# A change to a kernel

A Trainium2 kernel in raw Bass. Each change is traced through the code before it is run; then its result is given, and at the end why.

## The inputs

From the reference program:

~~~python
kernel_name = 'mk_cond_resid_d2_seqx_r4_60e2be'
~~~

The reference program's inputs, by name, type and shape:

~~~text
x: float32 [128, 64, 256]
condB_tauraws: float32 [128]
cond_256: float32 [128, 64]
condB_bn2: float32 [128]
cond_1024: float32 [128, 256]
itok_B_0_8: int32 [128]
L0_cond_tau_ctx: float32 []
L0_cond_Wg: float32 [256, 512]
L0_cond_bg: float32 [256]
L0_cond_Wn1: float32 [64, 256]
L0_cond_bn1: float32 [64]
L0_cond_Wsoma: float32 [256, 256]
L0_cond_bsoma: float32 [256]
L0_cond_Wtemp: float32 [256, 256]
L0_cond_btemp: float32 [256]
L0_cond_Wout: float32 [256, 256]
L0_cond_gamma: float32 [256]
L0_cond_beta: float32 [256]
L1_cond_W1: float32 [10, 256, 64]
L1_cond_b1: float32 [10, 64]
L1_cond_W2: float32 [10, 64, 256]
L1_cond_b2: float32 [10, 256]
L1_cond_gamma: float32 [10, 256]
L1_cond_beta: float32 [10, 256]
~~~

## The kernel

This version passes the check below. Parts that the changes do not touch are left out, as marked.

~~~python
from contextlib import ExitStack
import concourse.bass as bass
from concourse import mybir
F32 = mybir.dt.float32
F32R = mybir.dt.float32r
I32 = mybir.dt.int32
ALU = mybir.AluOpType
ACT = mybir.ActivationFunctionType
AX = mybir.AxisListType
P = 128
B, T, E, D = 128, 64, 256, 128
H = 64
L = 16
NK = T // L
SEQ = 8
TOK = SEQ * T
TILES = B // SEQ
# ... lines 18 to 23 stand in the diff
    def __init__(self, n, par, half, act_before, dve_before, phases=None, heavy=True, tail=True, front=True):
        self.n, self.par, self.heavy, self.tail, self.front = n, par, heavy, tail, front
        self.tail_loads = half + par
        a, v = [], []
# ... lines 28 to 63 stand in the diff
    def act(self, name, k=0):
        return self.a0 + self.a_order.index((name, k))
    def dve(self, name, k=0):
        return self.v0 + self.v_order.index((name, k))
# ... lines 68 to 75 left out
FILL = Pass(-1, 1, -1, 0, 0, heavy=False, tail=False)
FIRST = Pass(0, 0, 0, FILL.next_act(), FILL.next_dve(), tail=False)
SECOND = FULL = Pass(1, 1, 0, FIRST.next_act(), FIRST.next_dve())
FULL_ACT, FULL_DVE = len(FULL.a_order), len(FULL.v_order)
assert 2 * FULL_ACT % RING == 0 and 2 * FULL_DVE % RING == 0
def loop_pass(j, u):
    a, v = SECOND.next_act() + FULL_ACT * u, SECOND.next_dve() + FULL_DVE * u
    return Pass(2 * j + u + 2, u, j + 1, 2 * FULL_ACT * j + a, 2 * FULL_DVE * j + v, (a % RING, v % RING))
LOOPS = (TILES - 4) // 2
# ... lines 85 to 95 stand in the diff
    return (e * (LAGS - 1) + j - 1) % PRODS
PRODS = 4
def build(nc, xT_d, x_d, tau_d, wn2T_d, bn2_d, blend_d, ids_d, tauc_d, wgT_d, bg_d, wn1T_d, bn1_d,
          wsT_d, bs_d, wtT_d, bt_d, woT_d, gamma_d, beta_d, w1_d, b1_d, w2_d, rows_d, out_d):
    NL = w1_d.shape[0]
    ctx = ExitStack()
    with ctx:
        def sb(name, shape, dt=F32):
            return ctx.enter_context(nc.sbuf_tensor(name, shape, dt))
# ... lines 105 to 110 stand in the diff
        wgc = sb("wgc", [P, EH, E])
        wn2 = sb("wn2", [H, D])
        wt = sb("wt", [P, EH, E])
        wo = sb("wo", [P, EH, E])
# ... lines 115 to 118 left out
        taud = cols[:, 9:10]
        alpha = sb("alpha", [P, 2])
        gam0 = sb("gam0", [P, E])
        bet0 = sb("bet0", [P, E])
# ... lines 123 to 132 stand in the diff
        lang_i = sb("lang_i", [NL, 1], I32)
        lang = sb("lang", [NL, 1])
        idf = sb("idf", [NL, B])
        onehot = sb("onehot", [NL, B])
# ... lines 137 to 142 left out
        minus_half = sb("minus_half", [P, PAIRS])
        xT = sb("xT", [P, EH, TOK])
        xs = sb("xs", [P, 2, EH, TOK], F32R)
        xn = sb("xn", [P, PAIRS, E])
        rows = sb("rows", [P, PAIRS, 3, E])
        w1 = sb("w1", [P, PAIRS, EH, 2 * H])
        w2 = sb("w2", [P, PAIRS, E])
        ctxT = sb("ctxT", [P, EH, TOK])
        h1 = sb("h1", [H, TOK])
        soma = [sb(f"soma{i}", [P, EH, TOK]) for i in range(2)]
        g = [sb(f"g{i}", [P, EH, SEQ, T]) for i in range(2)]
# ... lines 154 to 170 stand in the diff
        gs = gate
        yT = gs
        hid = sb("hid", [P, PAIRS, P])
        stats = sb("stats", [P, PAIRS, 6])
        mv = sb("mv", [P, PAIRS, 2])
        ve = sb("ve", [P, PAIRS])
        rstd = sb("rstd", [P, PAIRS])
        stats2 = sb("stats2", [P, PAIRS, 6])
# ... lines 179 to 181 left out
        abank = [ctx.enter_context(nc.psum_tensor(f"abank{i}", [P, 512], F32)) for i in range(RING)]
        vbank = [ctx.enter_context(nc.psum_tensor(f"vbank{i}", [P, 512], F32)) for i in range(RING)]
        act_filled = sem("act_filled")
        act_taken = sem("act_taken")
        dve_filled = sem("dve_filled")
        dve_taken = sem("dve_taken")
        const_loaded = sem("const_loaded")
        ids_loaded = sem("ids_loaded")
        pool_const = sem("pool_const")
        dve_const = sem("dve_const")
        act_const = sem("act_const")
        pe_const = sem("pe_const")
        xT_loaded = sem("xT_loaded")
        xn_loaded = sem("xn_loaded")
        rows_loaded = sem("rows_loaded")
        w1_loaded = sem("w1_loaded")
        w2_loaded = sem("w2_loaded")
        xs_high = sem("xs_high")
# ... lines 200 to 205 stand in the diff
        mod_ready = sem("mod_ready")
        lags_added = sem("lags_added")
        xbeta_ready = sem("xbeta_ready")
        stats_done = sem("stats_done")
        rstd_ready = sem("rstd_ready")
        y_ready = sem("y_ready")
        yb_ready = sem("yb_ready")
        stats2_done = sem("stats2_done")
        rstd2_ready = sem("rstd2_ready")
        out_ready = sem("out_ready")
        stored = sem("stored")
        LAG_ADDS = 2 * (2 * (LAGS - 2) + 1)
        def by_chunk_step(ap):
# ... lines 219 to 224 stand in the diff
            return dram[bass.ds(n * TOK, TOK), :].rearrange("(p t) c -> t p c", p=PAIRS)
        block = ctx.enter_context(nc.Block())
        CONST_LOADS = 23
        @block.sync
        def _(sp):
# ... lines 230 to 232 left out
            def load_adapters(n):
                for q in range(SEQ):
                    lang_q = sp.value_load(ids[0:1, bass.ds(n * SEQ + q, 1)], min_val=0, max_val=NL - 1)
                    half = slice((q % 2) * T, (q % 2 + 1) * T)
# ... lines 237 to 288 left out
        def _(pe):
            def fill_act(use):
                if not isinstance(use, int) or use >= RING:
                    pe.wait_ge(act_taken, use - (RING - 1))
            def fill_dve(use):
                if not isinstance(use, int) or use >= RING:
                    pe.wait_ge(dve_taken, use - (RING - 1))
            def a_bank(s, name, k=0):
                return s.act_bank(abank, name, k)
            def v_bank(s, name, k=0):
                return s.dve_bank(vbank, name, k)
            def dense(bank, w, srcs, e, stop=True):
                for i, (k, src) in enumerate(srcs):
                    last = pe.matmul(bank[:], w[:, k, e * P:(e + 1) * P], src,
                                     start=(i == 0), stop=stop and i == len(srcs) - 1)
                return last
            def split_matmul(out, w, x, start=True, stop=True):
                for i, (a, b) in enumerate(((0, 1), (1, 0), (0, 0))):
                    last = pe.matmul(out, w(a), x(b), start=start and i == 0, stop=stop and i == 2)
                return last
            def split_dense(bank, w, e, width=P, m=P, start=True):
                for k in range(EH):
                    last = split_matmul(bank[0:m, :], lambda a: w[:, a, k, e * P:e * P + width], lambda a: xs[:, a, k, :],
                                        start and k == 0, k == EH - 1)
                return last
            def lag_bank(s, e, j):
                name = f"lag{e}"
                fill_dve(s.dve(name, j))
                bank = v_bank(s, name, j)[:].rearrange("c (b t) -> c b t", b=SEQ)
                m = mod[s.par]
                last = split_matmul(bank[:, :, NK * j:T], lambda a: lagw[:, a, j, e * P:(e + 1) * P],
                                    lambda a: mods[s.par][:, a, :, 0:NK * (L - j)])
                if 0 < j < L // 2:
                    last = pe.matmul(bank[:, :, 0:NK * j], lagw_far[:, L - j - LAGS, e * P:(e + 1) * P], m[:, :, 0:NK * j],
                                     start=True, stop=True)
                last.then_inc(dve_filled, 1)
            def front_gate(s, e):
# ... lines 326 to 328 left out
                split_dense(a_bank(s, "wg", e), wgx, e, start=False).then_inc(act_filled, 1)
            def front_n1(s):
                pe.wait_ge(xs_high, s.n + 2)
                pe.wait_ge(xs_low, s.n + 2)
                fill_act(s.act("n1"))
                split_dense(a_bank(s, "n1"), wn1, 0, H, H).then_inc(act_filled, 1)
            def front_soma(s, e):
                fill_act(s.act("soma", e))
                split_dense(a_bank(s, "soma", e), ws, e).then_inc(act_filled, 1)
            def front_mod(s):
# ... lines 339 to 362 stand in the diff
                    fill_act(s.act("temp", e))
                    src = temporal[1 - s.par]
                    dense(a_bank(s, "temp", e), wt, [(k, src[:, k, :, :].rearrange("c b t -> c (b t)")) for k in range(EH)], e)\
                        .then_inc(act_filled, 1)
            def tail_out(s):
                pe.wait_ge(gs_ready, EH * s.n)
                for h in range(2):
                    fill_dve(s.dve("out", h))
                    for i in range(2):
                        p = 2 * h + i
                        for k in range(EH):
                            last = pe.matmul(v_bank(s, "out", h)[:, i * E:(i + 1) * E], gs[:, k, p * P:(p + 1) * P],
                                             wo[:, k, :], start=(k == 0), stop=(k == EH - 1))
                    last.then_inc(dve_filled, 1)
            def tail_yT(s):
                pe.wait_ge(y_ready, PAIRS * s.n)
                for e in range(EH):
                    fill_act(s.act("yT", e))
                    for p in range(PAIRS):
                        last = pe.transpose(a_bank(s, "yT", e)[:, p * P:(p + 1) * P], y[:, p, e * P:(e + 1) * P], ident[:])
                    last.then_inc(act_filled, 1)
            def tail_w1(s):
                pe.wait_ge(act_taken, s.act("yT", 1) + 1)
                pe.wait_ge(w1_loaded, 16 * SEQ * s.n)
                fill_act(s.act("w1"))
                for p in range(PAIRS):
                    for k in range(EH):
                        last = pe.matmul(a_bank(s, "w1")[:, p * P:(p + 1) * P], w1[:, p, k, :],
                                         yT[:, k, p * P:(p + 1) * P], start=(k == 0), stop=(k == EH - 1))
                last.then_inc(act_filled, 1)
            def tail_w2(s, h):
                if h == 0:
                    pe.wait_ge(act_taken, s.act("w1") + 1)
                    pe.wait_ge(w2_loaded, 16 * SEQ * s.n)
                fill_dve(s.dve("w2", h))
                for i in range(2):
                    p = 2 * h + i
# ... lines 400 to 425 stand in the diff
                    if s.heavy:
                        for j in range(j0, j1):
                            lag_bank(s, e, j)
                if s.heavy:
# ... lines 430 to 435 stand in the diff
                lags(0, 3, 5)
                if s.tail:
# ... lines 438 to 488 stand in the diff
                pe.transpose(abank[3][:, e * P:(e + 1) * P], soma[0][:, e, 0:P], ident[:]).then_inc(pe_const, 1)
            pe.wait_ge(dve_const, DVE_ALL)
            pe.wait_ge(act_const, ACT_SPLIT)
            pe.wait_ge(pool_const, POOL_SPLIT)
            one_pass(FILL)
            one_pass(FIRST)
# ... lines 495 to 502 left out
        def _(act):
            def a_bank(s, name, k=0):
                return s.act_bank(abank, name, k)
# ... lines 506 to 529 left out
            def front_mod(s):
# ... lines 531 to 533 left out
                act.activation(by_chunk_step(flat(mod[1 - s.par])), in_time(a_bank(s, "n2")[:]), ACT.Sigmoid, bias=bn2c)\
                    .then_inc(act_taken, 1)
            def mod_high(s):
                act.wait_ge(mod_ready, s.n + 2)
                act.activation(mods[1 - s.par][:, 0, :, :], mod[1 - s.par][:], ACT.Copy).then_inc(mods_high, 1)
            def x_high(s):
                act.wait_ge(xT_loaded, 16 * (s.n + 2))
                act.activation(xs[:, 0, :, :], xT[:], ACT.Copy).then_inc(xs_high, 1)
            def adapter_hidden(s):
                m = s.n - 1
                act.wait_ge(dve_filled, s.v0)
                act.wait_ge(act_filled, s.act("w1") + 1)
                for p in range(PAIRS):
                    for b in range(2):
                        half = slice(b * H, (b + 1) * H)
                        i = act.activation(hid[half, p, b * T:(b + 1) * T],
# ... lines 550 to 578 stand in the diff
                    y_turned(s)
                if s.tail:
                    adapter_hidden(s)
                if s.front:
                    front_mod(s)
# ... lines 584 to 602 stand in the diff
                act.activation(soma[1][:, e, 0:P], abank[0][:, e * P:(e + 1) * P], ACT.Exp, bias=smax[:, e:e + 1],
                               accum_out=ssum[:, e:e + 1]).then_inc(act_const, 1)
            act.wait_ge(dve_const, DVE_ALL)
            act.activation(lagw[:, 0, 0, :], bw, ACT.Copy).then_inc(act_const, 1)
            act.activation(lagw[:, 0, 1:LAGS, :], lagw_raw, ACT.Copy).then_inc(act_const, 1)
            act.wait_ge(pool_const, POOL_ALL)
# ... lines 609 to 618 left out
        def _(pool):
# ... lines 620 to 635 left out
            def add_lags(s, e, j0, j1):
                base = LAG_ADDS * s.n
                dst, t0 = temporal[s.par], e * (LAG_ADDS // 2)
                for j in range(max(j0, 1), j1):
                    slot = prod[:, prod_slot(e, j), :].rearrange("c (b t) -> c b t", b=SEQ)
                    pool.wait_ge(dve_taken, s.dve(f"lag{e}", j) + 1)
                    parts = [(dst[:, e, :, NK * j:T], slot[:, :, NK * j:T])]
                    if j < L // 2:
                        parts.append((dst[:, e, :, NK * (L - j):T], slot[:, :, 0:NK * j]))
                    for i, (to, frm) in enumerate(parts):
                        done = t0 + 2 * (j - 1) + i
                        if j > 1 or i or e:
                            pool.wait_ge(lags_added, base + done)
                        pool.tensor_tensor(to, to, frm, ALU.add).then_inc(lags_added, 1)
# ... lines 650 to 655 left out
            def y_sums(s):
                m = s.n - 1
                r = rows
                pool.wait_ge(rows_loaded, 16 * SEQ * s.n)
                pool.wait_ge(y_ready, PAIRS * s.n)
                pool.tensor_tensor(r[:, :, 0, :], y[:], r[:, :, 0, :], ALU.add).then_inc(yb_ready, 1)
                pool.tensor_tensor(r[:, :, 2, :], y[:], r[:, :, 2, :], ALU.add).then_inc(yb_ready, 1)
            def one_pass(s):
                if s.front:
                    x_low(s)
                if s.heavy:
                    add_lags(s, 0, 0, 5)
                if s.tail:
                    x_plus_beta(s)
                    rstds(s, ve, rstd, stats_done, 5, rstd_ready)
                if s.heavy:
                    add_lags(s, 0, 5, LAGS)
# ... lines 673 to 692 stand in the diff
            pool.wait_ge(act_const, ACT_SPLIT)
            rest(lagw[:, 1, 0, :], bw, lagw[:, 0, 0, :], pool_const)
            rest(lagw[:, 1, 1:LAGS, :], lagw_raw, lagw[:, 0, 1:LAGS, :], pool_const)
            pool.wait_ge(pool_const, POOL_SPLIT)
            one_pass(FILL)
            one_pass(FIRST)
# ... lines 699 to 706 left out
        def _(dve):
            def v_bank(s, name, k=0):
                return s.dve_bank(vbank, name, k)
# ... lines 710 to 714 left out
            def lag_products(s, e, j0, j1):
                for j in range(j0, j1):
                    name = f"lag{e}"
                    dve.wait_ge(dve_filled, s.dve(name, j) + 1)
                    bank = v_bank(s, name, j)[:].rearrange("c (b t) -> c b t", b=SEQ)
                    if j == 0:
                        to = temporal[s.par][:, e, :, :]
                    else:
                        to = prod[:, prod_slot(e, j), :].rearrange("c (b t) -> c b t", b=SEQ)
                        prod_free(s, e, j)
                    last = dve.tensor_tensor(to[:, :, NK * j:T], bank[:, :, NK * j:T], g[s.par][:, e, :, 0:T - NK * j], ALU.mult)
                    if 0 < j < L // 2:
                        last = dve.tensor_tensor(to[:, :, 0:NK * j], bank[:, :, 0:NK * j], g[s.par][:, e, :, 0:NK * j], ALU.mult)
# ... lines 728 to 736 left out
            def gated_soma(s):
                for e in range(EH):
                    dve.wait_ge(act_taken, s.act("temp", e) + 1)
                    dve.tensor_tensor(gs[:, e, :], gate[:, e, :], soma[1 - s.par][:, e, :], ALU.mult).then_inc(gs_ready, 1)
            def gated_x(s, e):
                dve.wait_ge(act_taken, s.act("wg", e) + 1)
                ge = by_chunk_step(g[1 - s.par][:, e, :, :].rearrange("c b t -> c (b t)"))
                dve.tensor_tensor(ge, in_time(xT[:, e, :]), ge, ALU.mult).then_inc(g_ready, 1)
            def front_mod(s):
                dve.wait_ge(act_taken, s.act("n2") + 1)
# ... lines 747 to 758 stand in the diff
                dve.wait_ge(done, before + 2)
                dve.memset(waited[:], 0.0)
                for i in range(2):
                    dve.bn_aggr(mv_[:, 2 * h + i, :], st[:, 2 * h + i, :]).then_inc(done, 1)
                dve.wait_ge(done, before + 4)
                dve.tensor_scalar(ve_[:, 2 * h:2 * h + 2], mv_[:, 2 * h:2 * h + 2, 1], EPS, None, ALU.add).then_inc(done, 1)
            def first_norm(s):
# ... lines 766 to 769 left out
                dve.wait_ge(act_filled, s.a0)
                for h in range(2):
                    dve.wait_ge(dve_filled, s.dve("out", h) + 1)
                    bank = v_bank(s, "out", h)
# ... lines 774 to 788 left out
            def second_norm(s, h):
                m = s.n - 1
                r = rows
                if h == 0:
                    dve.wait_ge(yb_ready, 2 * s.n)
                    dve.wait_ge(rstd2_ready, 2 * m)
                two = slice(2 * h, 2 * h + 2)
                dve.wait_ge(dve_filled, s.dve("w2", h) + 1)
                dve.tensor_tensor(z[:, two, :], v_bank(s, "w2", h)[:].rearrange("t (i c) -> t i c", i=2), r[:, two, 0, :],
                                  ALU.add).then_inc(dve_taken, 1)
                dve.wait_ge(dve_taken, s.dve("w2", h) + 1)
                norm_stats([z[:, 2 * h + i, :] for i in range(2)], h, stats2, mv2, ve2, stats2_done, 14 * m + 7 * h)
                for i in range(2):
                    p = 2 * h + i
                    q = dve.scalar_tensor_tensor(z[:, p, :], z[:, p, :], mv2[:, p, 0:1], r[:, p, 1, :],
                                                 ALU.subtract, ALU.mult)
                    q.then_inc(stats2_done, 1)
            def second_residual(s):
                m = s.n - 1
                for p in range(PAIRS):
                    dve.wait_ge(stats2_done, 14 * m + 7 * (p // 2) + 6 + p % 2)
                    if p % 2 == 0:
# ... lines 811 to 840 stand in the diff
                if s.tail:
                    first_norm(s)
                lags(0, 5, 7)
# ... lines 844 to 874 stand in the diff
                instruction.then_inc(dve_const, 1)
                dve.wait_ge(dve_const, count[0])
            dve.wait_ge(act_const, 2)
            dve.wait_ge(pool_const, 3)
            a = alpha[:, 0:1]
# ... lines 880 to 899 stand in the diff
            step(dve.tensor_copy(lang[:], lang_i[:]))
            step(dve.tensor_copy(idf[:], ids_l[:]))
            step(dve.tensor_scalar(onehot[:], idf[:], lang[:], None, ALU.is_equal))
            assert count[0] == DVE_TABLES, count
            dve.wait_ge(pe_const, 2)
            step(dve.tensor_reduce(smax[:], abank[0][:, 0:EH * P].rearrange("c (e d) -> c e d", e=EH), AX.X, ALU.max))
            step(dve.tensor_scalar(smax[:], smax[:], -1.0, None, ALU.mult))
            assert count[0] == DVE_MAX, count
            dve.wait_ge(act_const, ACT_ALL)
# ... lines 909 to 912 left out
            dve.wait_ge(pe_const, PE_ALL)
            step(dve.tensor_copy(bw, abank[3][:, 0:E]))
            lags = [bw] + [lagw_raw[:, j, :] for j in range(LAGS - 1)] + [lagw_far[:, j, :] for j in range(L - LAGS)]
# ... lines 916 to 956 left out
~~~

## The check

Each version is built for the chip and then run in the instruction-level simulator with its race detector on. The run must end, and the outputs must be finite and agree with the reference within bounds. A version can fail by a data race, a semaphore race, a deadlock, NaN or inf, wrong values, a read of memory that it has not written, or a refusal by the build. The simulator fills memory that was never written with NaN and refuses most reads of bytes that still belong to an earlier tile. The race detector takes semaphore waits and drains, with what follows from them, as order. Queue order serves between TensorE's matmuls and transposes, except in the row-tile case below; on another engine it does not order a compute instruction's write after an earlier compute instruction's read, whatever the distance. It also counts as data races, when nothing orders them, two engines on one PSUM bank and 32-partition quadrant, reads included; two matmuls from different row tiles of one tiling mode into one bank and quadrant; and two Pool instructions in which different Q7 cores both read or both write the same 16 partitions, the cores being counted from each operand's start partition. A wait on an engine's compute instruction covers its earlier compute instructions. Most reads of SBUF or PSUM bytes last written under another tensor's name are refused, padding included.

## Change 1, to the kernel above

~~~diff
--- before.py
+++ after.py
@@ -18,6 +18,7 @@
 PAIRS = SEQ // 2
 EH = E // P
 LAGS = L // 2 + 1
+PARTS = P // 2 // L
 EPS = 1e-5
 RING = 4
 class Pass:
@@ -28,36 +29,33 @@
         if tail:
             a += [("temp", e) for e in range(EH)]
         if front:
-            a += [("n1", 0), ("soma", 0)]
+            a += [("n1", 0)]
+        if heavy:
+            a += [("modrows", j) for j in range(NK - 1)] + [("grows", i) for i in range(2 * (NK - 1))]
         if front:
-            a += [("wg", 0)]
+            a += [("soma", 0), ("wg", 0)]
         if tail:
-            a += [("yT", e) for e in range(EH)]
-        if tail:
-            a += [("w1", 0)]
+            a += [("yT", e) for e in range(EH)] + [("w1", 0)]
         if front:
-            a += [("n2", 0), ("wg", 1), ("soma", 1)] + [("gnat", s) for s in range(2)]
+            a += [("n2", 0), ("wg", 1), ("soma", 1)]
         if heavy:
-            a += [("carry", k) for k in range(1, NK)]
+            a += [("carry", i) for i in range(2)]
             v += [("lag0", j) for j in range(5)]
         if tail:
             v += [("out", s) for s in range(2)]
         if heavy:
-            v += [("lag0", j) for j in range(5, LAGS)] + [("lag1", j) for j in range(4)]
+            v += [("lag0", j) for j in range(5, LAGS)] + [("lag1", 0)] + [("chunk0", j) for j in range(NK - 1)]
+            v += [("lag1", j) for j in range(1, 3)]
         if tail:
             v += [("w2", 0)]
         if heavy:
-            v += [("lag1", j) for j in range(4, 6)]
+            v += [("chunk1", j) for j in range(NK - 1)]
         if tail:
             v += [("w2", 1)]
         if heavy:
-            v += [("lag1", j) for j in range(6, LAGS)]
-            v += [(f"state{k}", p) for k in range(1, 3) for p in range(PAIRS)]
-        if front:
-            v += [("modnat", 0)]
-        if heavy:
-            v += [("state3", p) for p in range(PAIRS)]
-            v += [("carryT", k) for k in range(1, NK)]
+            v += [("lag1", j) for j in range(3, 6)] + [("chunk2", j) for j in range(NK - 1)]
+            v += [("lag1", j) for j in range(6, 8)] + [("chunk3", j) for j in range(NK - 1)]
+            v += [("lag1", 8)] + [("carryT", i) for i in range(2)]
         self.a_order, self.v_order = a, v
         self.a0, self.v0 = act_before, dve_before
         self.phases = phases or (act_before % RING, dve_before % RING)
@@ -85,11 +83,11 @@
 SECOND_LAST = Pass(TILES - 2, 0, TILES // 2 - 1, FULL.a0 + FULL_ACT * (TILES - 3), FULL.v0 + FULL_DVE * (TILES - 3))
 LAST = Pass(TILES - 1, 1, TILES // 2 - 1, SECOND_LAST.next_act(), SECOND_LAST.next_dve(), front=False)
 DRAIN = Pass(TILES, 0, TILES // 2, LAST.next_act(), LAST.next_dve(), heavy=False, front=False)
-POOL_ALL = 7
+POOL_ALL = 8
 POOL_SPLIT = POOL_ALL + 3 + 2
-PE_TURNS, PE_ALL = EH + NK, EH + NK + EH
-ACT_HIGH = 2 + 3
-ACT_ALL = ACT_HIGH + (NK - 1) + 1 + EH
+PE_ALL = EH + 1 + EH
+ACT_HIGH = 2 + 4
+ACT_ALL = ACT_HIGH + 1 + EH
 ACT_SPLIT = ACT_ALL + 2
 DVE_TABLES, DVE_MAX, DVE_SOFTMAX, DVE_ALL = 32, 34, 37, 53
 def prod_slot(e, j):
@@ -105,6 +103,7 @@
         def sem(name):
             return ctx.enter_context(nc.semaphore(name))
         ident = sb("ident", [P, P])
+        identr = sb("identr", [P, P], F32R)
         wgx = sb("wgx", [P, 2, EH, E], F32R)
         wn1 = sb("wn1", [P, 2, EH, H], F32R)
         ws = sb("ws", [P, 2, EH, E], F32R)
@@ -123,10 +122,11 @@
         bw = sb("bw", [P, E])[:]
         lagw = sb("lagw", [P, 2, LAGS, E], F32R)
         lagw_far = sb("lagw_far", [P, L - LAGS, E])
-        revpow = sb("revpow", [P, T])
+        revpow = sb("revpow", [P, L])
+        pows = sb("pows", [P, 1 + NK * L])
         powsq = sb("powsq", [P, 8])
         carrypow = sb("carrypow", [P, 3 * L])
-        statepow = sb("statepow", [P, NK - 1, D])
+        carrypow2 = sb("carrypow2", [P, NK - 1, 2 * L])
         decay = sb("decay", [P, TOK])
         ids = sb("ids", [1, B], I32)
         ids_l = sb("ids_l", [NL, B], I32)
@@ -154,17 +154,19 @@
         mod = [sb(f"mod{i}", [P, SEQ, T]) for i in range(2)]
         mods = [sb(f"mods{i}", [P, 2, SEQ, T], F32R) for i in range(2)]
         temporal = [sb(f"temporal{i}", [P, EH, SEQ, T]) for i in range(2)]
-        gnat = [sb(f"gnat{i}", [P, PAIRS, 2, E]) for i in range(2)]
-        decmod = [sb(f"decmod{i}", [P, PAIRS, NK - 1, D]) for i in range(2)]
+        decmod = sb("decmod", [P, SEQ, L, NK - 1])
+        modparts = sb("modparts", [P, NK - 1, SEQ, PARTS, L], F32R)
+        gparts = sb("gparts", [P, EH, NK - 1, SEQ, PARTS, L], F32R)
+        modrows = sb("modrows", [P, NK - 1, PAIRS, D], F32R)
+        grows = sb("grows", [P, NK - 1, PAIRS, E], F32R)
         prod = sb("prod", [P, PRODS, TOK])
-        statepow_t = prod[:, 0, 0:(NK - 1) * P].rearrange("d (k t) -> d k t", t=P)
         lagw_raw = prod[:].rearrange("d s t -> d (s t)").rearrange("d (j c) -> d j c", c=E)
-        state = sb("state", [P, 2, PAIRS, 2 * E])
+        state = sb("state", [P, 2, NK - 1, 2 * E])
         raw = state[:].rearrange("c a p e -> c (a p e)")
         wgx_raw = raw[:, 0:EH * E].rearrange("c (k e) -> c k e", e=E)
         ws_raw = raw[:, EH * E:2 * EH * E].rearrange("c (k e) -> c k e", e=E)
         wn1_raw = raw[:, 2 * EH * E:2 * EH * E + EH * H].rearrange("c (k e) -> c k e", e=H)
-        carry = sb("carry", [P, NK, E])
+        carry = sb("carry", [P, NK - 1, E])
         gate = sb("gate", [P, EH, TOK])
         y = sb("y", [P, PAIRS, E])
         z = y
@@ -200,6 +202,9 @@
         xs_low = sem("xs_low")
         mods_high = sem("mods_high")
         mods_low = sem("mods_low")
+        decmod_ready = sem("decmod_ready")
+        parts_high = sem("parts_high")
+        parts_low = sem("parts_low")
         ctx_ready = sem("ctx_ready")
         g_ready = sem("g_ready")
         gs_ready = sem("gs_ready")
@@ -219,6 +224,10 @@
             return ap.rearrange("c (b p k) -> c b k p", b=SEQ, k=NK)
         def in_time(ap):
             return ap.rearrange("c (b k p) -> c b k p", b=SEQ, k=NK)
+        def steps_of(ap):
+            return ap.rearrange("c j b p -> c b p j")
+        def chunks_of(ap):
+            return ap.rearrange("c b (p k) -> c b p k", k=NK)[:, :, :, 0:NK - 1]
         def flat(buf):
             return buf[:].rearrange("d b t -> d (b t)")
         def pair_rows(dram, n):
@@ -339,24 +348,24 @@
                 pe.wait_ge(act_taken, s.act("n1") + 1)
                 fill_act(s.act("n2"))
                 pe.matmul(a_bank(s, "n2")[:], wn2[:], h1[:], start=True, stop=True).then_inc(act_filled, 1)
-            def g_by_token(s):
-                f = s.n + 1
-                pe.wait_ge(g_ready, EH * (f + 1))
-                for h in range(2):
-                    fill_act(s.act("gnat", h))
-                    for i in range(2):
-                        p = 2 * h + i
-                        for e in range(EH):
-                            last = pe.transpose(a_bank(s, "gnat", h)[:, i * E + e * P:i * E + (e + 1) * P],
-                                                g[1 - s.par][:, e, 2 * p:2 * p + 2, :].rearrange("c b t -> c (b t)"), ident[:])
+            def chunk_rows(s):
+                pe.wait_ge(parts_high, 6 * (s.n + 1))
+                pe.wait_ge(parts_low, 3 * (s.n + 1))
+                for j in range(NK - 1):
+                    fill_act(s.act("modrows", j))
+                    for p in range(PAIRS):
+                        last = pe.transpose(a_bank(s, "modrows", j)[:, p * D:(p + 1) * D].bitcast(F32R),
+                                            modparts[:, j, 2 * p:2 * p + 2, :, :].rearrange("d b r p -> d (b r p)"), identr[:])
                     last.then_inc(act_filled, 1)
-            def mod_by_token(s):
-                pe.wait_ge(mod_ready, s.n + 2)
-                fill_dve(s.dve("modnat"))
-                for p in range(PAIRS):
-                    last = pe.transpose(v_bank(s, "modnat")[:, p * D:(p + 1) * D],
-                                        mod[1 - s.par][:, 2 * p:2 * p + 2, :].rearrange("d b t -> d (b t)"), ident[:])
-                last.then_inc(dve_filled, 1)
+                for j in range(NK - 1):
+                    for h in range(2):
+                        fill_act(s.act("grows", 2 * j + h))
+                        for i in range(2):
+                            for e in range(EH):
+                                p = 2 * h + i
+                                last = pe.transpose(a_bank(s, "grows", 2 * j + h)[:, i * E + e * P:i * E + (e + 1) * P].bitcast(F32R),
+                                                    gparts[:, e, j, 2 * p:2 * p + 2, :, :].rearrange("c b r p -> c (b r p)"), identr[:])
+                        last.then_inc(act_filled, 1)
             def tail_temporal(s):
                 pe.wait_ge(dve_taken, s.v0)
                 for e in range(EH):
@@ -400,26 +409,39 @@
                     last = pe.matmul(v_bank(s, "w2", h)[:, i * E:(i + 1) * E], hid[:, p, :], w2[:, p, :],
                                      start=True, stop=True)
                 last.then_inc(dve_filled, 1)
-            def states(s, k):
-                for p in range(PAIRS):
-                    fill_dve(s.dve(f"state{k}", p))
-                    pe.matmul(v_bank(s, f"state{k}", p)[:], decmod[s.par][:, p, k - 1, :],
-                              gnat[s.par][:, p, :, :].rearrange("t b c -> t (b c)"), start=True, stop=True)\
-                        .then_inc(dve_filled, 1)
-            def carried(s, k):
-                fill_act(s.act("carry", k))
-                pe.wait_ge(dve_taken, s.dve(f"state{k}", PAIRS - 1) + 1)
-                bank = a_bank(s, "carry", k)
+            def chunk_sums(s, p):
+                if p == 0:
+                    pe.wait_ge(act_taken, s.act("grows", 2 * (NK - 1) - 1) + 1)
+                for j in range(NK - 1):
+                    fill_dve(s.dve(f"chunk{p}", j))
+                    for b in range(2):
+                        half = slice(b * P // 2, (b + 1) * P // 2)
+                        last = pe.matmul(v_bank(s, f"chunk{p}", j)[:, b * E:(b + 1) * E], modrows[half, j, p, :],
+                                         grows[half, j, p, :], start=True, stop=True)
+                    last.then_inc(dve_filled, 1)
+            def carried(s, p):
+                if p == 0:
+                    fill_act(s.act("carry", 1))
+                pe.wait_ge(dve_taken, s.dve(f"chunk{p}", NK - 2) + 1)
+                first, later = a_bank(s, "carry", 1), a_bank(s, "carry", p // 2)
+                col = E * (p // 2)
                 for b in range(2):
-                    for p in range(PAIRS):
-                        last = pe.matmul(bank[2 * L * p:2 * L * (p + 1), 0:E], carrypow[:, L * (1 - b):L * (3 - b)],
-                                         state[:, k % 2, p, b * E:(b + 1) * E], start=(b == 0), stop=(b == 1))
-                last.then_inc(act_filled, 1)
-            def carried_T(s, k):
-                pe.wait_ge(act_taken, s.act("carry", k) + 1)
-                fill_dve(s.dve("carryT", k))
-                for e in range(EH):
-                    last = pe.transpose(v_bank(s, "carryT", k)[:, e * P:(e + 1) * P], carry[:, k, e * P:(e + 1) * P], ident[:])
+                    pe.matmul(first[2 * L * p:2 * L * (p + 1), 0:E], carrypow[:, L * (1 - b):L * (3 - b)],
+                              state[:, p % 2, 0, b * E:(b + 1) * E], start=(b == 0), stop=(b == 1))
+                for b in range(2):
+                    to = later[2 * L * (2 * (p % 2) + b):2 * L * (2 * (p % 2) + b + 1), col:col + E]
+                    for j in range(NK - 1):
+                        last = pe.matmul(to, carrypow2[:, j, :], state[:, p % 2, j, b * E:(b + 1) * E],
+                                         start=(j == 0), stop=(j == NK - 2))
+                if p % 2 == 1:
+                    last.then_inc(act_filled, 1)
+            def carried_T(s, i):
+                pe.wait_ge(act_taken, s.act("carry", i) + 1)
+                fill_dve(s.dve("carryT", i))
+                for k, t in enumerate((2,) if i == 0 else (0, 1)):
+                    for e in range(EH):
+                        last = pe.transpose(v_bank(s, "carryT", i)[:, k * E + e * P:k * E + (e + 1) * P],
+                                            carry[:, t, e * P:(e + 1) * P], ident[:])
                 last.then_inc(dve_filled, 1)
             def one_pass(s):
                 def lags(e, j0, j1):
@@ -430,6 +452,9 @@
                     pe.wait_ge(mod_ready, s.n + 1)
                     pe.wait_ge(mods_high, s.n + 1)
                     pe.wait_ge(mods_low, s.n + 1)
+                def heavy(stage, k):
+                    if s.heavy:
+                        stage(s, k)
                 lags(0, 0, 3)
                 if s.tail:
                     tail_temporal(s)
@@ -438,51 +463,49 @@
                     tail_out(s)
                 if s.front:
                     front_n1(s)
+                if s.heavy:
+                    chunk_rows(s)
+                lags(0, 5, 7)
+                if s.front:
                     front_soma(s, 0)
-                lags(0, 5, LAGS)
+                lags(0, 7, LAGS)
                 if s.front:
                     front_gate(s, 0)
                 lags(1, 0, 1)
                 if s.tail:
                     tail_yT(s)
-                lags(1, 1, 2)
+                heavy(chunk_sums, 0)
                 if s.tail:
                     tail_w1(s)
                 if s.front:
                     front_mod(s)
-                lags(1, 2, 4)
+                lags(1, 1, 3)
                 if s.tail:
                     tail_w2(s, 0)
                 if s.front:
                     front_gate(s, 1)
-                lags(1, 4, 6)
+                heavy(chunk_sums, 1)
                 if s.tail:
                     tail_w2(s, 1)
                 if s.front:
                     front_soma(s, 1)
-                lags(1, 6, LAGS)
-                if s.heavy:
-                    states(s, 1)
-                if s.front:
-                    g_by_token(s)
-                if s.heavy:
-                    states(s, 2)
-                if s.front:
-                    mod_by_token(s)
-                if s.heavy:
-                    carried(s, 1)
-                    states(s, 3)
-                    carried(s, 2)
-                    carried(s, 3)
-                    for k in range(1, NK):
-                        carried_T(s, k)
+                lags(1, 3, 5)
+                heavy(carried, 0)
+                heavy(carried, 1)
+                lags(1, 5, 6)
+                heavy(chunk_sums, 2)
+                lags(1, 6, 8)
+                heavy(chunk_sums, 3)
+                heavy(carried, 2)
+                lags(1, 8, LAGS)
+                heavy(carried, 3)
+                heavy(carried_T, 0)
+                heavy(carried_T, 1)
             pe.wait_ge(pool_const, 2)
             pe.wait_ge(const_loaded, 16 * CONST_LOADS)
             for e in range(EH):
                 pe.transpose(abank[0][:, e * P:(e + 1) * P], bw[:, e * P:(e + 1) * P], ident[:]).then_inc(pe_const, 1)
             pe.wait_ge(dve_const, DVE_TABLES)
-            for k in range(1, NK):
-                pe.transpose(abank[1][:, (k - 1) * P:k * P], statepow_t[:, k - 1, :], ident[:]).then_inc(pe_const, 1)
             pe.matmul(abank[2][:, 0:B], b1d[:], onehot[:], start=True, stop=True).then_inc(pe_const, 1)
             pe.wait_ge(dve_const, DVE_SOFTMAX)
             for e in range(EH):
@@ -550,29 +573,48 @@
                                            a_bank(s, "w1")[half, p * P + b * T:p * P + (b + 1) * T], ACT.Relu,
                                            bias=b1g[half, bass.ds(m * SEQ + 2 * p + b, 1)])
                 i.then_inc(act_taken, 1)
-            def g_by_token(s):
-                if s.heavy and s.tail:
+            def parts_rounded(s):
+                act.wait_ge(decmod_ready, s.n + 1)
+                for r in (0, 1):
+                    act.activation(steps_of(modparts[:, :, :, r, :]), decmod[:], ACT.Copy).then_inc(parts_high, 1)
+                for e in range(EH):
+                    for r in (0, 2):
+                        act.activation(steps_of(gparts[:, e, :, :, r, :]), chunks_of(g[s.par][:, e, :, :]), ACT.Copy)\
+                            .then_inc(parts_high, 1)
+            def chunk_rows(s):
+                if s is not FIRST:
                     act.wait_ge(dve_filled, s.v0)
-                for h in range(2):
-                    act.wait_ge(act_filled, s.act("gnat", h) + 1)
-                    bank = a_bank(s, "gnat", h)[:].rearrange("t (i c) -> t i c", i=2)
-                    for b in range(2):
-                        half = slice(b * T, (b + 1) * T)
-                        i = act.activation(gnat[1 - s.par][half, 2 * h:2 * h + 2, b, :], bank[half, :, :], ACT.Copy)
-                    i.then_inc(act_taken, 1)
+                for j in range(NK - 1):
+                    act.wait_ge(act_filled, s.act("modrows", j) + 1)
+                    act.activation(modrows[:, j, :, :].rearrange("t a d -> t (a d)"), a_bank(s, "modrows", j)[:], ACT.Copy)\
+                        .then_inc(act_taken, 1)
+                for j in range(NK - 1):
+                    for h in range(2):
+                        act.wait_ge(act_filled, s.act("grows", 2 * j + h) + 1)
+                        act.activation(grows[:, j, 2 * h:2 * h + 2, :].rearrange("t a c -> t (a c)"),
+                                       a_bank(s, "grows", 2 * j + h)[:], ACT.Copy).then_inc(act_taken, 1)
             def carried(s):
                 if s is not FIRST:
                     act.wait_ge(dve_filled, s.v0)
-                for k in range(1, NK):
-                    act.wait_ge(act_filled, s.act("carry", k) + 1)
-                    act.activation(carry[:, k, :], a_bank(s, "carry", k)[:, 0:E], ACT.Copy).then_inc(act_taken, 1)
+                for i in range(2):
+                    act.wait_ge(act_filled, s.act("carry", i) + 1)
+                    if i == 0:
+                        act.activation(carry[:, 2, :], a_bank(s, "carry", 0)[:, 0:E], ACT.Copy).then_inc(act_taken, 1)
+                    else:
+                        act.activation(carry[:, 0:2, :].rearrange("t a c -> t (a c)"), a_bank(s, "carry", 1)[:], ACT.Copy)\
+                            .then_inc(act_taken, 1)
             def one_pass(s):
                 if s.front:
                     x_high(s)
+                if s.heavy:
+                    parts_rounded(s)
                 if s.tail:
                     temporal_gate(s)
                 if s.front:
                     front_hidden(s)
+                if s.heavy:
+                    chunk_rows(s)
+                if s.front:
                     front_soma(s, 0)
                     front_gate(s, 0)
                 if s.tail:
@@ -584,19 +626,16 @@
                     front_gate(s, 1)
                     mod_high(s)
                     front_soma(s, 1)
-                if s.front:
-                    g_by_token(s)
                 if s.heavy:
                     carried(s)
             act.wait_ge(const_loaded, 16 * CONST_LOADS)
             act.activation(alpha[:, 0:1], taud, ACT.Sigmoid, scale=-1.0).then_inc(act_const, 1)
             act.activation(alpha[:, 1:2], tauc, ACT.Sigmoid, scale=-1.0).then_inc(act_const, 1)
+            act.wait_ge(pool_const, 2)
+            act.activation(identr[:], ident[:], ACT.Copy).then_inc(act_const, 1)
             for w, r in ((wgx, wgx_raw), (ws, ws_raw), (wn1, wn1_raw)):
                 act.activation(w[:, 0, :, :], r, ACT.Copy).then_inc(act_const, 1)
-            act.wait_ge(pe_const, 2 + NK - 1)
-            for k in range(1, NK):
-                act.activation(statepow[:, k - 1, :], abank[1][:, (k - 1) * P:k * P], ACT.Copy).then_inc(act_const, 1)
-            act.wait_ge(pe_const, 2 + NK)
+            act.wait_ge(pe_const, EH + 1)
             act.activation(b1g[:], abank[2][:, 0:B], ACT.Copy).then_inc(act_const, 1)
             act.wait_ge(dve_const, DVE_MAX)
             for e in range(EH):
@@ -673,20 +712,23 @@
                 if s.tail:
                     y_sums(s)
                 if s.heavy:
-                    add_lags(s, 1, 0, 5)
+                    add_lags(s, 1, 0, 3)
                 if s.tail:
                     rstds(s, ve2, rstd2, stats2_done, 7, rstd2_ready)
                 if s.front:
                     mod_low(s)
                 if s.heavy:
-                    add_lags(s, 1, 5, LAGS)
+                    add_lags(s, 1, 3, LAGS)
             pool.memset(ident[:], 0.0).then_inc(pool_const, 1)
             pool.wait_ge(pool_const, 1)
             pool.affine_select(out=ident[:], in_=ident[:], compare_op=ALU.not_equal, fill=1.0, base=0,
                                pattern=[[-1, P]], channel_multiplier=1).then_inc(pool_const, 1)
             pool.iota(lang_i[:], pattern=[[0, 1]], base=0, channel_multiplier=1).then_inc(pool_const, 1)
-            for buf in (*gnat, hid, minus_half):
-                pool.memset(buf[:], 0.0 if buf is not minus_half else -0.5).then_inc(pool_const, 1)
+            pool.memset(hid[:], 0.0).then_inc(pool_const, 1)
+            pool.memset(minus_half[:], -0.5).then_inc(pool_const, 1)
+            pool.memset(modparts[:, :, :, PARTS - 1, :].bitcast(F32), 0.0).then_inc(pool_const, 1)
+            for e in range(EH):
+                pool.memset(gparts[:, e, :, :, PARTS - 1, :].bitcast(F32), 0.0).then_inc(pool_const, 1)
             pool.wait_ge(act_const, ACT_HIGH)
             for w, r in ((wgx, wgx_raw), (ws, ws_raw), (wn1, wn1_raw)):
                 rest(w[:, 1, :, :], r, w[:, 0, :, :], pool_const)
@@ -747,12 +789,16 @@
                 dve.tensor_scalar(flat(mod[1 - s.par]), flat(mod[1 - s.par]), 0.5, None, ALU.add)\
                     .then_inc(mod_ready, 1)
             def decayed_mod(s):
-                dve.wait_ge(dve_filled, s.dve("modnat") + 1)
-                bank = v_bank(s, "modnat")
-                for p in range(PAIRS):
-                    i = dve.tensor_tensor(decmod[1 - s.par][:, p, :, :], bank[:, None, p * D:(p + 1) * D].to_broadcast([P, NK - 1, D]),
-                                          statepow[:], ALU.mult)
-                i.then_inc(dve_taken, 1)
+                dve.tensor_tensor(decmod[:], chunks_of(mod[s.par][:]),
+                                  revpow[:, None, :, None].to_broadcast([P, SEQ, L, NK - 1]), ALU.mult).then_inc(decmod_ready, 1)
+            def parts_rest(s):
+                dve.wait_ge(decmod_ready, s.n + 1)
+                dve.wait_ge(parts_high, 6 * (s.n + 1))
+                dve.tensor_tensor(steps_of(modparts[:, :, :, 2, :]), decmod[:], steps_of(modparts[:, :, :, 0, :]).bitcast(F32),
+                                  ALU.subtract).then_inc(parts_low, 1)
+                for e in range(EH):
+                    dve.tensor_tensor(steps_of(gparts[:, e, :, :, 1, :]), chunks_of(g[s.par][:, e, :, :]),
+                                      steps_of(gparts[:, e, :, :, 0, :]).bitcast(F32), ALU.subtract).then_inc(parts_low, 1)
             def norm_stats(src, h, st, mv_, ve_, done, before):
                 for i in range(2):
                     dve.bn_stats(st[:, 2 * h + i, :], src[i]).then_inc(done, 1)
@@ -811,30 +857,42 @@
                         dve.wait_ge(rstd2_ready, 2 * m + 1 + p // 2)
                     dve.scalar_tensor_tensor(z[:, p, :], z[:, p, :], rstd2[:, p:p + 1], rows[:, p, 2, :],
                                              ALU.mult, ALU.add).then_inc(out_ready, 1)
-            def blended_states(s, k):
-                if k > 2:
-                    dve.wait_ge(act_filled, s.act("carry", k - 2) + 1)
-                elif s is not FIRST:
+            def blended_sums(s, p):
+                if p == 2:
+                    dve.wait_ge(act_filled, s.act("carry", 0) + 1)
+                elif p == 0 and s is not FIRST:
                     dve.wait_ge(act_filled, s.a0)
-                for p in range(PAIRS):
-                    dve.wait_ge(dve_filled, s.dve(f"state{k}", p) + 1)
-                    dve.tensor_tensor(state[:, k % 2, p, :].rearrange("d (b c) -> d b c", b=2),
-                                      v_bank(s, f"state{k}", p)[:].rearrange("d (b c) -> d b c", b=2),
+                for j in range(NK - 1):
+                    dve.wait_ge(dve_filled, s.dve(f"chunk{p}", j) + 1)
+                    dve.tensor_tensor(state[:, p % 2, j, :].rearrange("d (b c) -> d b c", b=2),
+                                      v_bank(s, f"chunk{p}", j)[:].rearrange("d (b c) -> d b c", b=2),
                                       bw[:, None, :].to_broadcast([P, 2, E]), ALU.mult).then_inc(dve_taken, 1)
             def add_carried(s):
                 dve.wait_ge(lags_added, LAG_ADDS * (s.n + 1))
-                for k in range(1, NK):
-                    dve.wait_ge(dve_filled, s.dve("carryT", k) + 1)
-                    to = temporal[s.par][:].rearrange("c e b (p k) -> c e (b p) k", k=NK)[:, :, :, k]
-                    dve.tensor_tensor(to, to, v_bank(s, "carryT", k)[:, 0:EH * P].rearrange("c (e r) -> c e r", e=EH),
-                                      ALU.add).then_inc(dve_taken, 1)
+                sums = temporal[s.par][:].rearrange("c e b (p k) -> c e (b p) k", k=NK)
+                half = SEQ // 2 * L
+                dve.wait_ge(dve_filled, s.dve("carryT", 0) + 1)
+                to = sums[:, :, 0:half, 2:NK]
+                dve.tensor_tensor(to, to, v_bank(s, "carryT", 0)[:, 0:E].rearrange("c (e r k) -> c e r k", e=EH, k=2), ALU.add)\
+                    .then_inc(dve_taken, 1)
+                dve.wait_ge(dve_filled, s.dve("carryT", 1) + 1)
+                bank = v_bank(s, "carryT", 1)
+                to = sums[:, :, half:, 2:NK]
+                dve.tensor_tensor(to, to, bank[:, E:2 * E].rearrange("c (e r k) -> c e r k", e=EH, k=2), ALU.add)
+                to = sums[:, :, :, 1]
+                dve.tensor_tensor(to, to, bank[:, 0:E].rearrange("c (e r) -> c e r", e=EH), ALU.add).then_inc(dve_taken, 1)
             def one_pass(s):
                 def lags(e, j0, j1):
                     if s.heavy:
                         lag_products(s, e, j0, j1)
+                def heavy(stage, *k):
+                    if s.heavy:
+                        stage(s, *k)
+                heavy(decayed_mod)
                 lags(0, 0, 3)
                 if s.front:
                     context(s)
+                heavy(parts_rest)
                 if s.tail:
                     gated_soma(s)
                 lags(0, 3, 5)
@@ -844,31 +902,29 @@
                 if s.tail:
                     first_residual(s)
                 lags(0, 7, LAGS)
-                lags(1, 0, 2)
+                lags(1, 0, 1)
+                heavy(blended_sums, 0)
                 if s.front:
                     gated_x(s, 0)
-                lags(1, 2, 4)
+                lags(1, 1, 3)
                 if s.front:
                     front_mod(s)
                 if s.tail:
                     second_norm(s, 0)
-                lags(1, 4, 6)
+                heavy(blended_sums, 1)
+                if s.tail:
+                    second_norm(s, 1)
                 if s.front:
                     gated_x(s, 1)
-                if s.tail:
-                    second_norm(s, 1)
-                lags(1, 6, LAGS)
-                if s.heavy:
-                    blended_states(s, 1)
+                lags(1, 3, 5)
                 if s.tail:
                     second_residual(s)
-                if s.heavy:
-                    blended_states(s, 2)
-                if s.front:
-                    decayed_mod(s)
-                if s.heavy:
-                    blended_states(s, 3)
-                    add_carried(s)
+                lags(1, 5, 6)
+                heavy(blended_sums, 2)
+                lags(1, 6, 8)
+                heavy(blended_sums, 3)
+                lags(1, 8, LAGS)
+                heavy(add_carried)
             count = [0]
             def step(instruction):
                 count[0] += 1
@@ -880,20 +936,21 @@
             step(dve.tensor_copy(powsq[:, 0:1], a))
             for i in range(1, 6):
                 step(dve.tensor_tensor(powsq[:, i:i + 1], powsq[:, i - 1:i], powsq[:, i - 1:i], ALU.mult))
-            step(dve.memset(revpow[:, T - 1:T], 1.0))
+            step(dve.memset(revpow[:, L - 1:L], 1.0))
+            for i in range(4):
+                m = 1 << i
+                step(dve.tensor_scalar(revpow[:, L - 2 * m:L - m], revpow[:, L - m:L], powsq[:, i:i + 1], None, ALU.mult))
+            step(dve.tensor_copy(pows[:, 1:2], a))
             for i in range(6):
                 m = 1 << i
-                step(dve.tensor_scalar(revpow[:, T - 2 * m:T - m], revpow[:, T - m:T], powsq[:, i:i + 1], None, ALU.mult))
+                step(dve.tensor_scalar(pows[:, m + 1:2 * m + 1], pows[:, 1:m + 1], powsq[:, i:i + 1], None, ALU.mult))
             step(dve.memset(carrypow[:], 0.0))
-            step(dve.tensor_copy(carrypow[:, L:L + 1], a))
-            for i in range(4):
-                m = 1 << i
-                step(dve.tensor_scalar(carrypow[:, L + m:L + 2 * m], carrypow[:, L:L + m], powsq[:, i:i + 1], None, ALU.mult))
-            step(dve.memset(statepow_t, 0.0))
-            for k in range(1, NK):
-                for b in range(2):
-                    row = statepow_t[:, k - 1, b * T:(b + 1) * T].rearrange("d (p q) -> d q p", q=NK)
-                    step(dve.tensor_copy(row[:, 0:k, :], revpow[:, T - k * L:T].rearrange("d (q p) -> d q p", p=L)))
+            step(dve.tensor_copy(carrypow[:, L:2 * L], pows[:, 1:L + 1]))
+            step(dve.memset(carrypow2[:], 0.0))
+            later = carrypow2[:].rearrange("d j (t k) -> d j k t", k=2)
+            for j, k in ((0, 2), (0, 3), (1, 2), (1, 3), (2, 3)):
+                first = L * (k - 1 - j) + 1
+                step(dve.tensor_copy(later[:, j, k - 2, :], pows[:, first:first + L]))
             step(dve.memset(decay[:], 1.0))
             step(dve.tensor_scalar(decay[:], decay[:], alpha[:, 1:2], None, ALU.mult))
             step(dve.memset(decay[:].rearrange("c (b t) -> c b t", t=T)[:, :, 0:1], 0.0))
~~~

### Trace

1. Inventory, in diff order.
 - Constants and orders: `PARTS = P // 2 // L` = 4. `a_order` gains three modrows and six grows uses, and carry becomes two. `v_order` gains chunk0 to chunk3 (three uses each) and two carryT, and loses state and modnat.
 - Counts: POOL_ALL 8, PE_ALL 5, ACT_HIGH 6, ACT_ALL 9.
 - Buffers: identr, pows, carrypow2, single decmod, modparts, gparts, modrows and grows arrive. gnat and statepow go. state and carry shrink.
 - Semaphores: decmod_ready, parts_high, parts_low.
 - PE: chunk_rows, chunk_sums, a new carried and carried_T, and a new pass order.
 - ACT: parts_rounded, chunk_rows, carried and the identr setup.
 - Pool: memsets of the last part, and add_lags split at 3.
 - DVE: decayed_mod, parts_rest, blended_sums, add_carried and new tables.

2. Orders and counts. In a full pass the A uses are temp 2, n1 1, modrows 3, grows 6, soma/wg 2, yT 2, w1 1, n2/wg/soma 3, carry 2, which is 22; 44 % 4 = 0. The V uses are lags 18, out 2, w2 2, chunk 12, carryT 2, which is 36; 72 % 4 = 0. The PE order after `lags(1, 0, 1)` is chunk0, lag1 1-2, w2 0, chunk1, w2 1, lag1 3-5, chunk2, lag1 6-7, chunk3, lag1 8, carryT. That equals `v_order`. ACT drains modrows, grows, soma 0, wg 0 in `a_order`. Both rings agree.

3. Setup counts. DVE: powsq 6, revpow 1+4 gives 11, pows 1+6 gives 18, carrypow 2 gives 20, carrypow2 1+5 gives 26, decay 3 gives 29, lang/idf/onehot gives 32 = DVE_TABLES. Pool: memset ident, select, iota, hid, minus_half, modparts, two gparts: 8. ACT: 2+1+3 = 6, b1g 7, two Exp 9. PE: 2 transposes, b1 product 3 (`EH + 1`), two more 5. All agree.

4. Tables. `revpow` ends in 1.0 at 15 and fills 14, 12-13, 8-11, 0-7. `pows` index 1 is a, and index i becomes a^i up to 64. The largest carrypow2 slice starts at 16*2+1 = 33 and ends at 49, inside 65. Column 0 is never read. No unwritten table byte is consumed.

5. Space. Removed bytes per partition: gnat 16384, decmod 12288, statepow 1536, carry 1024, state 4096, revpow 192, total 35520. Added: decmod 1536, modparts 6144, gparts 12288, modrows 6144, grows 12288, identr 512, pows 260, carrypow2 384, total 39556. Growth is 4036. Some declarations are left out, so the exact total cannot be formed. The printed buffers come to about 203,000 of about 212,800, which leaves roughly 10 KB for the unprinted ones. `raw` needs 1152 floats of state's 3072.

6. Are the parts written before PE reads them? ACT writes modparts parts 0 and 1 and gparts parts 0 and 2: 2 + 2*2 = 6 increments, matching `6 * (s.n + 1)`. DVE writes modparts part 2 and gparts part 1 for both e: 3. Pool zeroes part 3, and PE waits on POOL_SPLIT before FILL. The products per row block are hi*hi, hi*lo, lo*hi and 0, the intended split. A transposed row index is b*64 + r*16 + p, so each batch owns one half of 128 rows.

7. Reuse of parts and decmod. In pass n+1 ACT overwrites modparts after having waited, in pass n, for `act_filled` of the last grows transpose, so PE has read it. DVE overwrites decmod after pass-n waits on chunk products, which PE issued only after ACT's grows copies; ACT's own decmod reads precede those. g is read by ACT after `decmod_ready`, a DVE instruction behind the g writes, and a wait on an engine covers its earlier ones. These are ordered.

8. chunk_sums is next. PE waits `act_taken` for the last grows, so modrows and grows are complete. For each j:
 `half = slice(b * P // 2, (b + 1) * P // 2)`
 `pe.matmul(v_bank(s, f"chunk{p}", j)[:, b * E:(b + 1) * E], modrows[half, j, p, :], grows[half, j, p, :], start=True, stop=True)`.
 Run p=0, j=0. At b=0 both operands sit on partitions 0-63, contraction 64, with output [128, 256] at columns 0-255. At b=1 the operands sit on partitions 64-127, with output [128, 256] at columns 256-511 of the same 2 KiB bank. M is 128, so each output touches all four quadrants.

9. Is this pair legal and ordered? The array row tile follows the operands' start partition, so b=0 is row tile 0 and b=1 is row tile 64 of the same 64-row mode. The Trainium skill's "PSUM — Partial Sum Buffer" says two TensorE writes from different row tiles of one tiling mode into one bank and quadrant collide, even where columns may differ, and that software must synchronise them. `fill_dve` stands before the b loop, not inside it, and `then_inc(dve_filled, 1)` is on the last product only. No wait lies between b=0 and b=1. Queue order, which serves other PE pairs, is withdrawn by the check across row tiles. So the two writes are unordered on a shared bank and quadrant. This happens for every p and j of every heavy pass, first in FIRST.

10. Did the older form have this? It contracted all 128 rows: `decmod[s.par][:, p, k - 1, :]` against gnat with zeroed off-halves. That padding was removed with the gnat memset. The other printed products (hid with w2, yT with w1) use all partitions, so the half slices are new here.

11. Remaining places. `carried` contracts 128 partitions and writes 32- or 64-row column groups. Its groups are completed one after another: in bank carry 1, p=2,3 use columns 256-511 after the first groups closed, so a cleared has_written bit loses nothing. state slot p%2 is rewritten at p=2 after `act_filled` of carry 0, which covers p=0 and p=1. At p=3 the same wait holds. add_carried takes t=2 at chunk steps 2,3 for the first four batches from carry 0, and t=0,1 from carry 1, matching `(2,)` and `(0, 1)`. Waits on PE completions cover the banks.

12. Weighing. Counts, tables, parts and reuse hold in the printed lines. The half-row products in chunk_sums put row tiles 0 and 64 into one bank and all its quadrants with nothing between them, on every schedule. The numbers would probably come out right in a sequential simulation, but the race detector is expected to report a data race at the first chunk0 pair.

Verdict before the run: it fails with a data race (chance of passing: 6 in 100).

### Result

The version failed with a data race.

~~~text
RaceCondition: Single-core race (core 0)
READ(mod0) without proper synchronization with prior op WRITE(mod0) which is DVE instruction #57, but this READ is only synchronized with DVE instructions through #55.
Prior Instruction I-4992 : DVE TensorScalarPtr wait:S[act_taken]>=4 out=[dt.float32@mod0_set:[[512, 128], [1, 512]]] in=[dt.float32@mod0_set:[[512, 128], [1, 512]], 0.5] op0=AluOpType.add reverse0=False op1=AluOpType.bypass reverse1=False apply_transpose=False is_tensor_scalar_addr=False is_scalar_tensor_tensor=False is_tensor_tensor_scan=False negate_second_output=False  update:S[mod_ready]++1
Current Instruction I-4995 : DVE TensorTensor out=[dt.float32@decmod_set:[[384, 128], [1, 384]]] in=[dt.float32@mod0_set:[[512, 128], [4, 128], [1, 3]], dt.float32@revpow_set:[[16, 128], [0, 8], [1, 16], [0, 3]]] op=AluOpType.mult  update:S[decmod_ready]++1
~~~

## Trying a fix

The message says that DVE I-4995, which multiplies `mod0` by `revpow` into `decmod`, reads `mod0` after DVE #57 (I-4992), the add of 0.5 that raises `mod_ready`; the read is ordered only through #55. FILL's `front_mod` writes `mod[1 - s.par]`, and FIRST now opens with `heavy(decayed_mod)`, whose body lost its only wait. Queue order does not make that add visible. `mod_ready` is 1 after FILL, so pass n must wait for `s.n + 1`, inside `decayed_mod` before its read. Step 9's fault stands as well: `chunk_sums` writes one bank from row tiles 0 and 64 unordered. Issuing all three lower halves, waiting on the last one's semaphore, then issuing the upper halves keeps the banks and `dve_filled` counts.

~~~diff
--- before.py
+++ after.py
@@ -206,4 +206,5 @@
         parts_high = sem("parts_high")
         parts_low = sem("parts_low")
+        half_summed = sem("half_summed")
         ctx_ready = sem("ctx_ready")
         g_ready = sem("g_ready")
@@ -413,11 +414,16 @@
                 if p == 0:
                     pe.wait_ge(act_taken, s.act("grows", 2 * (NK - 1) - 1) + 1)
-                for j in range(NK - 1):
-                    fill_dve(s.dve(f"chunk{p}", j))
-                    for b in range(2):
-                        half = slice(b * P // 2, (b + 1) * P // 2)
+                for b in range(2):
+                    half = slice(b * P // 2, (b + 1) * P // 2)
+                    for j in range(NK - 1):
+                        if b == 0:
+                            fill_dve(s.dve(f"chunk{p}", j))
                         last = pe.matmul(v_bank(s, f"chunk{p}", j)[:, b * E:(b + 1) * E], modrows[half, j, p, :],
                                          grows[half, j, p, :], start=True, stop=True)
-                    last.then_inc(dve_filled, 1)
+                        if b == 1:
+                            last.then_inc(dve_filled, 1)
+                    if b == 0:
+                        last.then_inc(half_summed, 1)
+                        pe.wait_ge(half_summed, PAIRS * s.n + p + 1)
             def carried(s, p):
                 if p == 0:
@@ -790,4 +796,5 @@
                     .then_inc(mod_ready, 1)
             def decayed_mod(s):
+                dve.wait_ge(mod_ready, s.n + 1)
                 dve.tensor_tensor(decmod[:], chunks_of(mod[s.par][:]),
                                   revpow[:, None, :, None].to_broadcast([P, SEQ, L, NK - 1]), ALU.mult).then_inc(decmod_ready, 1)
~~~

The DVE wait orders the add before the product, and the wait on `half_summed` puts row tile 0's writes before row tile 64's. Heavy passes run from n = 0 with four increments each, so `PAIRS * s.n + p + 1` counts exactly. Three banks are claimed early, but a ring of four needs only earlier uses taken, so no deadlock follows. The remaining risk is a fault in left-out lines or in the later stages, which the first run never reached. Chance of passing: 77 in 100.

The patched version passed the check.

The run confirms that the patched version is free of reported races; it was not run on a chip. The `mod_ready` wait cures the reported fault. The `half_summed` hunk also orders the two row tiles, but no run tested it alone. It gives up overlap: each pair's upper halves wait for all three lower halves, so DVE can take no bank of that pair before then. The change stays otherwise whole.

## Why change 1 failed

The check decides it: on DVE, queue position does not make a write visible to a later read. Before the change, `decayed_mod` read a PSUM bank after `dve.wait_ge(dve_filled, s.dve("modnat") + 1)`, and PE had itself waited on `mod_ready` before filling that bank.

Chip: unclear. The Trainium skill's "VectorE: DVE Perf Modes" says the pipeline drain does not make a same-engine read-after-write safe, yet one intervening DVE op removed the stale read. Here `gated_x(s, 1)` intervenes.

The trace in hindsight. Right forecast, wrong cause: step 9's row-tile pair decided it, and the message names mod0 on DVE.

Step 12, "expected to report a data race at the first chunk0 pair": false; the report is I-4992 against I-4995. Step 7 closed with "These are ordered" without testing the `mod` read of `decayed_mod`. Step 11, "32- or 64-row column groups": false; every output of `carried` is `2 * L` = 32 rows. Step 1, where `v_order` "gains" two carryT: false; the old order held three, and the diff cuts them to two.

Step 10, "The other printed products (hid with w2, yT with w1) use all partitions": false for the products it does not name; `pe.matmul(a_bank(s, "n2")[:], wn2[:], h1[:], start=True, stop=True)` contracts `H` = 64 partitions. Its two named products do use all 128.

The order lengths 22 and 36, the setup counts and the growth of 4036 bytes recount correctly. So does "about 203,000": the printed SBUF declarations add up to about 202,950 bytes per partition. Only the left-out declarations stay open.

Step 9's pair stands in the code of change 1, and by the PSUM page of the Trainium skill it is a real chip hazard, though not run there. The patched version orders it with `half_summed`. The failing run stopped before it and the passing run already had it mended, so the results do not settle whether the check would have reported it.

To carry over. When a change moves a DVE, ACT or Pool read of a buffer that the same engine wrote, or drops the cross-engine detour it went through, find the semaphore wait or drain that orders the last write of that buffer before the read, from the first pass on.
